# Bias set-up before the recurrence: bias layout in DRAM, the constants that spread it, the first-step banks, and the order of the start-up work on all five engines

A Trainium2 kernel in raw Bass, reviewed for correctness before it was run.

## The reference

~~~python
import numpy as np
import jax
import jax.numpy as jnp
def _softmax(x, axis=-1):
    return jax.nn.softmax(x, axis=axis)
def _gelu(x):
    return jax.nn.gelu(x, approximate=True)
def _silu(x):
    return jax.nn.silu(x)
def _sigmoid(x):
    return jax.nn.sigmoid(x)
def _layernorm(x, axis=-1, eps=1e-05):
    m = jnp.mean(x, axis=axis, keepdims=True)
    v = jnp.var(x, axis=axis, keepdims=True)
    return (x - m) / jnp.sqrt(v + eps)
def _scatter_add(tgt, idx, src, axis=0):
    return tgt.at[idx].add(src)
def _segment_sum(src, seg, n):
    return jax.ops.segment_sum(src, seg, n)
kernel_name = 'mk_cond_resid_d2_seqx_r4_4a3a72'
def setup_inputs(seed: int=0):
    np.random.seed(seed)
    _w = jnp.asarray
    def _rec_inputs():
        import jax
        import jax.numpy as jnp
        _rk = jax.random.key(seed)
        x = -1.394e-06 + 0.9999 * jax.random.normal(jax.random.fold_in(_rk, 1), (32, 64, 512), jnp.float32)
        _lenS = 64 - jax.random.randint(jax.random.fold_in(_rk, 7), (32,), 0, max(1, 64 // 4) + 1, jnp.int32)
        _lenS2 = 64 - jax.random.randint(jax.random.fold_in(_rk, 8), (32,), 0, max(1, 64 // 4) + 1, jnp.int32)
        cond_2048 = -0.00499425 + 1.0058 * jax.random.normal(jax.random.fold_in(_rk, 11), (32, 512), jnp.float32)
        return (x, cond_2048)
    x, cond_2048 = _rec_inputs()
    def _L0_cond_setup():
        import jax, jax.numpy as jnp
        import numpy as np
        B, T, D = (16, 128, 512)
        key = jax.random.key(seed)
        k0, k1, k2, k3 = jax.random.split(key, 4)
        scale = 1.0 / np.sqrt(D)
        return {'initial_state': jax.random.normal(k0, (B, D), jnp.float32), 'inputs': jax.random.normal(k1, (B, T, D), jnp.float32), 'W_ih': jax.random.normal(k2, (D, 3 * D), jnp.float32) * scale, 'W_hh': jax.random.normal(k3, (D, 3 * D), jnp.float32) * scale, 'b_ih': jnp.zeros((3 * D,), jnp.float32), 'b_hh': jnp.zeros((3 * D,), jnp.float32)}
    _L0_cond_all = _L0_cond_setup()
    _L0_cond_in = {k: v for k, v in _L0_cond_all.items() if k in ('W_ih', 'W_hh', 'b_ih', 'b_hh')}
    del _L0_cond_all
    def _L1_cond_setup():
        import jax, jax.numpy as jnp
        import numpy as np
        NUM_BLOCKS = 8
        NUM_LAYERS = 4
        EPS = 1e-06
        key = jax.random.key(seed)
        ks = jax.random.split(key, 6)
        B, S, H = (4, 1024, 512)
        inputs = jax.random.normal(ks[0], (B, S, H), dtype=jnp.float32)
        query_vectors = jax.random.normal(ks[1], (NUM_LAYERS, H), dtype=jnp.float32) * 0.01
        lim = float(np.sqrt(6.0 / (H + H)))
        Wk = jax.random.uniform(ks[2], (H, H), minval=-lim, maxval=lim, dtype=jnp.float32)
        Wo = jax.random.uniform(ks[3], (H, H), minval=-lim, maxval=lim, dtype=jnp.float32)
        rms_weight = jnp.ones((H,), dtype=jnp.float32)
        ln_gamma = jnp.ones((H,), dtype=jnp.float32)
        ln_beta = jnp.zeros((H,), dtype=jnp.float32)
        return {'inputs': inputs, 'layer_idx': 1, 'rms_weight': rms_weight, 'query_vectors': query_vectors, 'Wk': Wk, 'Wo': Wo, 'ln_gamma': ln_gamma, 'ln_beta': ln_beta}
    _L1_cond_all = _L1_cond_setup()
    _L1_cond_in = {k: v for k, v in _L1_cond_all.items() if k in ('rms_weight', 'Wk', 'Wo', 'ln_gamma', 'ln_beta')}
    del _L1_cond_all
    return {'x': x, 'cond_2048': cond_2048, 'L0_cond_W_ih': _L0_cond_in['W_ih'], 'L0_cond_W_hh': _L0_cond_in['W_hh'], 'L0_cond_b_ih': _L0_cond_in['b_ih'], 'L0_cond_b_hh': _L0_cond_in['b_hh'], 'L1_cond_rms_weight': _L1_cond_in['rms_weight'], 'L1_cond_Wk': _L1_cond_in['Wk'], 'L1_cond_Wo': _L1_cond_in['Wo'], 'L1_cond_ln_gamma': _L1_cond_in['ln_gamma'], 'L1_cond_ln_beta': _L1_cond_in['ln_beta']}
def reference(x, cond_2048, L0_cond_W_ih, L0_cond_W_hh, L0_cond_b_ih, L0_cond_b_hh, L1_cond_rms_weight, L1_cond_Wk, L1_cond_Wo, L1_cond_ln_gamma, L1_cond_ln_beta):
    import jax
    import jax.numpy as jnp
    def _L0_cond_ref(initial_state, inputs, W_ih, W_hh, b_ih, b_hh):
        import jax, jax.numpy as jnp
        import numpy as np
        B, T, D = (16, 128, 512)
        def cell(h, x):
            gi = x @ W_ih + b_ih
            gh = h @ W_hh + b_hh
            i_r, i_z, i_n = jnp.split(gi, 3, axis=-1)
            h_r, h_z, h_n = jnp.split(gh, 3, axis=-1)
            r = jax.nn.sigmoid(i_r + h_r)
            z = jax.nn.sigmoid(i_z + h_z)
            n = jnp.tanh(i_n + r * h_n)
            h_new = (1.0 - z) * n + z * h
            return (h_new, h_new)
        xs = jnp.swapaxes(inputs, 0, 1)
        _, hs = jax.lax.scan(cell, initial_state, xs)
        return jnp.swapaxes(hs, 0, 1)
    def _L1_cond_ref(inputs, layer_idx, rms_weight, query_vectors, Wk, Wo, ln_gamma, ln_beta):
        import jax, jax.numpy as jnp
        import numpy as np
        NUM_BLOCKS = 8
        NUM_LAYERS = 4
        EPS = 1e-06
        B, S, H = inputs.shape
        block_size = max(1, S // NUM_BLOCKS)
        n_blocks = S // block_size
        block_repr = inputs.reshape(B, n_blocks, block_size, H).sum(axis=2)
        keys = jnp.einsum('bnh,kh->bnk', block_repr, Wk)
        rms = jnp.sqrt(jnp.mean(keys * keys, axis=-1, keepdims=True) + EPS)
        keys = keys / rms * rms_weight
        q = query_vectors[layer_idx]
        scores = jnp.einsum('bnh,h->bn', keys, q)
        attn = jax.nn.softmax(scores, axis=-1)
        attended = jnp.einsum('bn,bnh->bh', attn, block_repr)
        attended = jnp.broadcast_to(attended[:, None, :], (B, S, H))
        proj = jnp.einsum('bsh,kh->bsk', attended, Wo)
        x = inputs + proj
        mu = jnp.mean(x, axis=-1, keepdims=True)
        var = jnp.mean((x - mu) ** 2, axis=-1, keepdims=True)
        out = (x - mu) / jnp.sqrt(var + EPS) * ln_gamma + ln_beta
        return out
    x = x + _L0_cond_ref(cond_2048, x, L0_cond_W_ih, L0_cond_W_hh, L0_cond_b_ih, L0_cond_b_hh)
    x = x + _L1_cond_ref(x, 1, L1_cond_rms_weight, cond_2048, L1_cond_Wk, L1_cond_Wo, L1_cond_ln_gamma, L1_cond_ln_beta)
    return x
_drawn_inputs = setup_inputs
def setup_inputs(seed=0):
    import zlib
    import numpy as np
    out = dict(_drawn_inputs(seed))
    spreads = {'L0_cond_b_ih': (0.0, 0.1),
     'L0_cond_b_hh': (0.0, 0.1),
     'L1_cond_rms_weight': (1.0, 0.2),
     'L1_cond_ln_gamma': (1.0, 0.2),
     'L1_cond_ln_beta': (0.0, 0.1)}
    factors = {}
    for name, (base, spread) in spreads.items():
        noise = np.random.default_rng([zlib.crc32(name.encode()), seed]).standard_normal(out[name].shape)
        drawn = base * np.exp(spread * noise) if base else spread * noise
        out[name] = jnp.asarray(drawn.astype(out[name].dtype))
    for name, factor in factors.items():
        out[name] = (out[name] * factor).astype(out[name].dtype)
    return out
~~~

## The kernel before

This version passed the check below.

Parts that the change does not touch are left out, as marked.

~~~python
from contextlib import ExitStack
import concourse.bass as bass
from concourse import mybir
F32 = mybir.dt.float32
F32R = mybir.dt.float32r
ALU = mybir.AluOpType
ACT = mybir.ActivationFunctionType
AX = mybir.AxisListType
B, T, D = 32, 64, 512
P = 128
NJ = D // P
G3 = 3 * P
Q = P // B
NQ = T // Q
S = 8
NB = T // S
NI = NQ // Q
EPS = 1e-6
def gru_block_attention(nc, x_tok_d, x_t_d, cond_d, w_ih_d, w_hh_d, bias_d, recs_d, rows_d, wk_t_d,
                        wo_t_d, out):
    ctx = ExitStack()
    with ctx:
        def sb(name, shape, dt=F32):
            return ctx.enter_context(nc.sbuf_tensor(name, shape, dt))
        def pb(name):
            return ctx.enter_context(nc.psum_tensor(name, [P, 512], F32))
        def sem(name):
            return ctx.enter_context(nc.semaphore(name))
# ... lines 29 to 34 left out
        x1t = sb("x1t", [P, NQ, NJ, P])
        gcx = sb("gcx", [P, NQ, D])
        xt_hi = sb("xt_hi", [P, NJ, P], F32R)
        xt_lo = sb("xt_lo", [P, NJ, P], F32R)
# ... lines 39 to 47 left out
        ident = sb("ident", [P, P])
        same_b = sb("same_b", [P, P])
        tok_of_b = sb("tok_of_b", [P, P])
        step_of_tok = sb("step_of_tok", [P, Q])
# ... lines 52 to 64 left out
        s2_tok = sb("s2_tok", [P, NQ])
        s2_steps = sb("s2_steps", [P, NQ, Q])
        s2 = sb("s2", [P, NQ])
        wo_sum = sb("wo_sum", [P, NJ])
        key_ss, key_dot = sb("key_ss", [P, 2]), sb("key_dot", [P, 2])
        key_rms, score = sb("key_rms", [P, 2]), sb("score", [P, 2])
        score_n = sb("score_n", [P, 2, NJ])
        end = w_hh[:].rearrange("p k n -> p (k n)")
        small, probs = end[:, 27 * P:27 * P + 17], end[:, 27 * P + 17:27 * P + 17 + NB - 1]
        last_key, top, share = small[:, 0:2], small[:, 2:4], small[:, 4:6]
        last_var, last_rms, neg_max, prob_sum, top_max, denom = (small[:, c:c + 1] for c in range(6, 12))
        cp_sums, cp_const, inv, inv_d = small[:, 12:14], small[:, 14:15], small[:, 15:16], small[:, 16:17]
        att_first, att_t, cp, cp_t, cp_sq, cp_beta = (end[:, c * P:(c + 1) * P] for c in range(6))
        gcp_own, gcp_all, cross_own, rstd_of, stats_trash = (end[:, c * P:(c + 4) * P] for c in range(6, 26, 4))
        cross, var, rstd, rstd_tok, s2c = (end[:, 26 * P + c * NQ:26 * P + (c + 1) * NQ] for c in range(5))
        keys_wq, b_of_tok, last_hs, last_part = b_in[:, 0:D], b_in[:, D:D + P], b_in[:, D + P:D + 2 * P], b_in[:, D + 2 * P:D + 3 * P]
        gmask = b_in[:, 2 * D:3 * D].rearrange("p (j u) -> p j u", j=NJ)
        w_stage = gcx[:, 0:12, :].rearrange("p q n -> p (q n)").rearrange("p (k n) -> p k n", k=NJ)
        bias_rows, bias_rec = gcx[0:2 * NJ, 12, :], gcx[:, 13, :]
        zeros, own_rows, rms_tok = gcx[:, 14, 0:P], gcx[0:2 * NJ, 14, P:2 * P], gcx[:, 15, :]
        gates_ps, keys_ps = pb("gates_ps"), pb("keys_ps")
        gi_ps = [pb("gi_ps0"), pb("gi_ps1")]
        small_ps, third_ps, fourth_ps = pb("small_ps"), pb("third_ps"), pb("fourth_ps")
        first_ps = [pb("first_ps"), keys_ps, third_ps, fourth_ps]
        b_in_ps = [gi_ps[0], gi_ps[1], small_ps, gates_ps]
        out_ps = [first_ps[0], third_ps, small_ps, gi_ps[1], gates_ps, gi_ps[0]]
        cross_ps = [keys_ps, gi_ps[0], keys_ps]
        parts_i = [(0,), (1,), (2, 3)]
        w_ih_in = [sem(f"w_ih_in{k}") for k in range(NJ)]
        w_hh_in = [sem(f"w_hh_in{k}") for k in range(NJ)]
        bias_in, consts_in, wk_in, wo_in, h0_in, x_first_in = (
            sem("bias_in"), sem("consts_in"), sem("wk_in"), sem("wo_in"), sem("h0_in"),
            sem("x_first_in"))
        x_t_in, x_tok_in, h_tok_in = sem("x_t_in"), sem("x_tok_in"), sem("h_tok_in")
        gi_moved = [sem("gi_moved0"), sem("gi_moved1")]
        zeros_made, own_made, made = sem("zeros_made"), sem("own_made"), sem("made")
        warmed, pe_warmed, bias_laid, bias_kept, first_laid, first_seeded, b_in_laid = (
            sem("warmed"), sem("pe_warmed"), sem("bias_laid"), sem("bias_kept"), sem("first_laid"),
            sem("first_seeded"), sem("b_in_laid"))
        wq_ready, beta_turned, gmask_made, step_made = (
            sem("wq_ready"), sem("beta_turned"), sem("gmask_made"), sem("step_made"))
        w_hi_ready, w_lo_ready, b_in_ready = sem("w_hi_ready"), sem("w_lo_ready"), sem("b_in_ready")
        x_hi_ready, x_lo_ready = sem("x_hi_ready"), sem("x_lo_ready")
        gi_done, gi_tok_ready = sem("gi_done"), sem("gi_tok_ready")
# ... lines 109 to 143 left out
        def gi_cols(j):
            return slice(j * G3, (j + 1) * G3)
        def gates_bank(t):
            return first_ps[t] if isinstance(t, int) and t < Q else gates_ps
        def by_step(tile):
            return tile.rearrange("p (c t) -> p c t", t=Q)
        def x1t_of(quad):
            return x1t[:, quad] if isinstance(quad, int) else x1t[:, bass.ds(quad, 1)].rearrange("p o k c -> p (o k) c")
        def gcx_of(quad):
            return gcx[:, quad] if isinstance(quad, int) else gcx[:, bass.ds(quad, 1)].rearrange("p o n -> p (o n)")
        def column(tile, quad):
            return tile[:, quad:quad + 1] if isinstance(quad, int) else tile[:, bass.ds(quad, 1)]
        def spread_rstd(eng, part):
            owns = parts_i[part]
            cols, size = slice(owns[0] * Q, (owns[-1] + 1) * Q), len(owns)
            mask = tok_of_b[:].rearrange("p (b t) -> p b t", t=Q)[:, None].broadcast_to([P, size, B, Q])
            scale = rstd[:, cols].rearrange("p (i t) -> p i t", i=size)[:, :, None].broadcast_to([P, size, B, Q])
            eng.tensor_tensor(rstd_of[:, owns[0] * P:(owns[-1] + 1) * P].rearrange("p (i b t) -> p i b t", i=size, t=Q),
                              mask, scale, ALU.mult).then_inc(rstd_spread, 1)
        block = ctx.enter_context(nc.Block())
        @block.sync
        def _(sp):
# ... lines 166 to 222 left out
            for j in range(NJ):
                sp.dma_start(recs[j * B:(j + 1) * B].rearrange("p c u -> p (c u)"),
                             recs_d[j:j + 1, :].broadcast_to([B, 4 * P])).then_inc(consts_in, 16)
            sp.dma_start(tok_consts[:].rearrange("p c n -> p (c n)"), rows_d[None, 0:2 * D].broadcast_to([P, 2 * D])
                         ).then_inc(consts_in, 16)
            sp.dma_start(rms_tok, rows_d[None, 2 * D:].broadcast_to([P, D])).then_inc(consts_in, 16)
            move_gi(0, -1)
            sp.wait_ge(w_lo_ready, NJ)
            sp.wait_ge(gates_ready, 1)
            steps(0, first=True)
            with sp.Fori(1, NB - 1) as i:
                steps(i)
            steps(NB - 1, last=True)
            for j in range(NJ):
                if j == 0:
                    sp.wait_ge(h_ready, 3 * T)
                    sp.wait_ge(x1_ready, NQ - 1)
                sp.dma_start(h_tok[:, j * P:(j + 1) * P], hist[j * B:(j + 1) * B, Q:S, :]).then_inc(h_tok_in, 16)
            for quad in range(NQ):
                sp.wait_ge(out_ready, quad + 1)
                sp.dma_start(out[:, quad, :], gcx[:, quad, :]).then_inc(out_stored, 16)
            sp.wait_ge(out_stored, 16 * NQ)
        @block.gpsimd
        def _(pool):
            pool.memset(own_rows, 0.0).then_inc(own_made, 1)
            own = own_rows.rearrange("p (j b) -> p j b", j=NJ)
            for half_ in range(2):
                pool.wait_ge(own_made, 1 + half_)
                pool.affine_select(out=own, in_=own, compare_op=ALU.not_equal, fill=1.0, base=-NJ * half_,
                                   pattern=[[-1, NJ], [0, B]], channel_multiplier=1).then_inc(own_made, 1)
            pool.memset(ident[:], 0.0).then_inc(made, 1)
            pool.memset(same_b[:], 0.0).then_inc(made, 1)
            pool.memset(tok_of_b[:], 0.0).then_inc(made, 1)
            pool.memset(own_n[:], 0.0).then_inc(made, 1)
            pool.memset(half[:], -0.5).then_inc(made, 1)
            pool.memset(key_ss[:], 0.0).then_inc(made, 1)
            pool.memset(key_dot[:], 0.0).then_inc(made, 1)
            pool.wait_ge(made, 7)
            pool.affine_select(out=ident[:], in_=ident[:], compare_op=ALU.not_equal, fill=1.0, base=0,
                               pattern=[[-1, P]], channel_multiplier=1).then_inc(made, 1)
            for g in range(NJ):
                rows = slice(g * B, (g + 1) * B)
                v = same_b[rows, :].rearrange("p (j b) -> p j b", j=NJ)
                w = tok_of_b[rows, :].rearrange("p (b t) -> p b t", t=Q)
                pool.wait_ge(made, 8 + 3 * g)
                pool.affine_select(out=v, in_=v, compare_op=ALU.not_equal, fill=1.0, base=0,
                                   pattern=[[0, NJ], [-1, B]], channel_multiplier=1).then_inc(made, 1)
                pool.wait_ge(made, 9 + 3 * g)
                pool.affine_select(out=w, in_=w, compare_op=ALU.not_equal, fill=1.0, base=0,
                                   pattern=[[-1, B], [0, Q]], channel_multiplier=1).then_inc(made, 1)
                pool.wait_ge(made, 10 + 3 * g)
                pool.memset(own_n[rows, g:g + 1], 1.0).then_inc(made, 1)
            def save_block(nb):
                wait(pool, br_ready, nb + 1)
                pool.tensor_copy(br_all[:, bass.ds(nb * P, P)], br_cur[:])
                pool.tensor_copy(br_t[:, :, bass.ds(nb * B, B)],
                                 br_turned[:].rearrange("p (k b) -> p k b", k=NJ)).then_inc(br_saved, 1)
            with pool.Fori(1, NB) as i:
                save_block(i - 1)
            pool.wait_ge(gi_tok_ready, T - Q)
            pool.tensor_tensor(gmask, gamma_rec[:, None, :].broadcast_to([P, NJ, P]),
                               own_n[:, :, None].broadcast_to([P, NJ, P]), ALU.mult).then_inc(gmask_made, 1)
            pool.wait_ge(key_var_ready, 1)
            pool.tensor_tensor(key_rms[:], key_ss[:], half[:, 0:2], ALU.pow).then_inc(key_rms_ready, 1)
            pool.wait_ge(last_var_ready, 1)
            pool.tensor_tensor(last_rms, last_var, half[:, 0:1], ALU.pow).then_inc(last_rms_ready, 1)
        @block.scalar
        def _(act):
            def split_x(quad):
                wait(act, x_t_in, quad * 16)
                wait(act, gi_done, (quad - 1) * Q)
                act.activation(xt_hi[:], x1t_of(quad), ACT.Copy).then_inc(x_hi_ready, 1)
            def keep_b_in(j):
                act.activation(b_in[:, gi_cols(j)], b_in_ps[j][:, 0:G3], ACT.Copy).then_inc(b_in_ready, 1)
            act.dma_start(bias_rows, bias_d).then_inc(bias_in, 16)
            act.wait_ge(zeros_made, 1)
            act.activation(scalar_warm[:], zeros[:, 0:1], ACT.Sigmoid).then_inc(warmed, 1)
            for k in range(NJ):
                if k == NJ - 1:
                    act.wait_ge(pe_warmed, Q + 1)
                    split_x(1)
                    act.wait_ge(b_in_laid, NJ)
                    keep_b_in(0)
                act.wait_ge(w_ih_in[k], 16)
                act.activation(w_ih_hi[:, k, :], w_stage[:, k, :], ACT.Copy).then_inc(w_hi_ready, 1)
            for j in range(1, NJ):
                keep_b_in(j)
            act.wait_ge(first_seeded, Q)
            act.activation(bhh_n[:], bias_rec[:, 3 * P:], ACT.Copy)
            def seed_n():
                act.activation(gates_ps[:, 3 * P:], bhh_n[:], ACT.Copy).then_inc(seeded, 1)
            def seed_rz(i, s, t):
                if s % Q == 0:
                    for tok in range(2):
                        wait(act, gi_moved[tok], (i * 2 + s // Q) * 32)
                first = (s % Q) * G3
                act.activation(gates_ps[:, P:3 * P], gi[:, (s // Q) % 2, first + P:first + G3], ACT.Copy
                               ).then_inc(seeded, 1)
            def square_keys(group):
                rows = slice(0, (4 - group) * B)
                act.wait_ge(keys_ready, group + 1)
                act.activation(third_ps[rows, :], gi_ps[group][rows, :], ACT.Square,
                               accum_out=key_ss[rows, group:group + 1]).then_inc(key_sq_ready, 1)
            def token_stats(quad, trash=third_ps[:]):
                wait(act, x1_ready, quad + 1)
                act.activation(trash, gcx_of(quad), ACT.Copy, scale=-1.0 / D, accum_out=column(x_mean, quad)
# ... lines 329 to 355 left out
            def move_s2(first, quads, bank, col):
                for g in range(NJ):
                    rows = slice(g * B, (g + 1) * B)
                    v = bank[rows, col:col + quads * Q].rearrange("p (i g t) -> p i g t", g=Q, t=Q)[:, :, g, :]
                    ins = act.activation(s2[rows, first:first + quads].rearrange("p (i t) -> p i t", t=Q), v,
                                         ACT.Copy, scale=1.0 / D)
                ins.then_inc(s2_moved, 1)
            def step(i, s, peeled=False, last=False):
# ... lines 364 to 367 left out
                if seeds:
                    wait(act, rh_ready, t + 1)
                    seed_n()
                for number, c in enumerate((slice(0, B), slice(B, P))):
                    wait(act, n_pre_ready[number], t + 1)
                    act.activation(n[:, c], n[:, c], ACT.Tanh).then_inc(n_ready, 1)
# ... lines 374 to 393 left out
                if last and s == 4:
                    act.wait_ge(mask_laid, 1)
                    act.activation(b_of_tok, small_ps[:, 0:P], ACT.Copy).then_inc(mask_ready, 1)
                if last and s == 5:
                    add_beta(NQ - 2)
# ... lines 399 to 425 left out
            def root(part):
                owns = parts_i[part]
                cols = slice(owns[0] * Q, (owns[-1] + 1) * Q)
                act.wait_ge(var_ready, part + 1)
                act.activation(rstd[:, cols], var[:, cols], ACT.Sqrt).then_inc(std_ready, 1)
# ... lines 431 to 446 left out
        def _(pe):
# ... lines 448 to 462 left out
            def keys(group, part):
                if part == 0:
                    pe.wait_ge(gi_tok_ready, T - 1 - Q + group)
                    pe.wait_ge(wk_in, 16)
                    pe.wait_ge(br_saved, (4, NB - 1)[group])
                rows = slice(0, (4 - group) * B)
                for k in range(part * 2, part * 2 + 2):
                    mm = pe.matmul(gi_ps[group][rows, :], br_t[:, k, group * P:group * P + (4 - group) * B],
                                   wk_t[:, k, :], start=(k == 0), stop=(k == NJ - 1))
                if part == 1:
                    mm.then_inc(keys_ready, 1)
            def step(i, s, first=False, last=False):
# ... lines 475 to 478 left out
                for k in range(NJ):
# ... lines 480 to 483 left out
                    for j in range(NJ):
                        mm = pe.matmul(gates_bank(t)[j * B:(j + 1) * B, P:], before[:, k * B:(k + 1) * B],
                                       chunk(w_hh, k, j), start=False, stop=(k == NJ - 1), skip_group_check=True)
                mm.then_inc(gates_ready, 1)
                if not (last and t + 5 >= T):
                    gi_chunk(t + 5, s + 5, i * 2 + (s + 5) // Q)
                if last and 3 <= s < S - 1:
                    keys((s - 3) // 2, (s - 3) % 2)
                if last and s == 3:
                    pe.matmul(small_ps[:, 0:P], tok_of_b[0:B, :], same_b[0:B, :], start=True, stop=True
                              ).then_inc(mask_laid, 1)
                if last and s == 5:
                    pe.wait_ge(s2_split, 1)
                    pe.wait_ge(mask_ready, 1)
                    lay_s2(0, NQ - Q, small_ps, P)
            def lay_s2(first, quads, bank, col):
                pe.matmul(bank[:, col:col + quads * Q], b_of_tok,
                          s2_steps[:, first:first + quads, :].rearrange("p q t -> p (q t)"), start=True, stop=True
                          ).then_inc(s2_laid, 1)
            pe.wait_ge(zeros_made, 2)
            for t in (1, 3, 2, 0):
                pe.matmul(first_ps[t][:], xt_hi[:, 0, :], xt_hi[:], start=True, stop=True).then_inc(pe_warmed, 1)
            def keep_warm(times):
                for _ in range(times):
                    mm = pe.matmul(gates_ps[:], xt_hi[:, 0, :], xt_hi[:], start=True, stop=True)
                return mm
            keep_warm(1)
            pe.wait_ge(own_made, 3)
            pe.wait_ge(bias_in, 16)
            pe.matmul(small_ps[:], own_rows, bias_rows, start=True, stop=True).then_inc(bias_laid, 1)
            keep_warm(2).then_inc(pe_warmed, 1)
            pe.wait_ge(x_first_in, 16)
            for k in range(NJ):
                pe.wait_ge(w_ih_in[k], 16)
                for t in range(Q):
                    if k == 1:
                        pe.wait_ge(first_seeded, t + 1)
                    for j in range(NJ):
                        mm = pe.matmul(first_ps[t][j * B:(j + 1) * B, 0:G3], x1t[:, 0, k, t::Q],
                                       w_stage[:, k, gi_cols(j)], start=False, stop=False, skip_group_check=True)
                    if k == 0:
                        mm.then_inc(first_laid, 1)
                if k == 1:
                    pe.wait_ge(made, 8 + 3 * NJ)
                    for j in range(NJ):
                        rows = slice(j * B, (j + 1) * B)
                        pe.matmul(b_in_ps[j][:], same_b[rows, :], bias_rec[rows, :], start=True, stop=True,
                                  tile_position=(j * B, 0)).then_inc(b_in_laid, 1)
            pe.wait_ge(w_hi_ready, NJ)
            pe.wait_ge(b_in_ready, 1)
            gi_chunk(Q, Q, 1, lo_last=True)
            pe.wait_ge(b_in_ready, NJ)
            for s in range(S):
                step(0, s, first=True)
            with pe.Fori(1, NB - 1) as i:
                for s in range(S):
                    step(i, s)
            for s in range(S):
                step(NB - 1, s, last=True)
            def lay_x1(quad):
                bank = out_ps[quad % len(out_ps)]
                if quad == NQ - 1:
                    pe.wait_ge(x1t_ready, NQ)
                if quad >= len(out_ps):
                    pe.wait_ge(out_ready, quad - len(out_ps) + 1)
                elif bank is gates_ps:
                    pe.wait_ge(gcp_kept, 1)
                elif bank is cross_ps[1]:
                    pe.wait_ge(cross_step, 4)
                v = bank[:].rearrange("p (j k u) -> p k j u", j=NJ, k=NJ)
                for k in range(NJ):
                    pe.matmul(v[:, k], x1t[:, quad, k, :], ident[:], is_transpose=True, start=(k == 0), stop=False,
                              skip_group_check=True)
            def recurrence_layout(dst, stationary, w):
                for k in range(NJ):
# ... lines 559 to 562 left out
            pe.wait_ge(score_ready, 1)
            pe.matmul(fourth_ps[:, 0:NB], same_b[:], score_n[:].rearrange("p h n -> p (h n)"),
                      start=True, stop=True).then_inc(scores_ps_ready, 1)
            pe.wait_ge(s2_moved, 1)
            pe.wait_ge(beta_added, NQ)
# ... lines 568 to 576 left out
            pe.wait_ge(probs_ready, 1)
            pe.matmul(fourth_ps[:, 0:2], same_b[:], last_key, start=True, stop=True).then_inc(last_sums_ready, 1)
            lay_x1(2)
            pe.wait_ge(att_t_ready, 1)
            recurrence_layout(gi_ps[0], att_t, wo_t).then_inc(first_proj_ready, 1)
            lay_x1(3)
            for _ in range(2):
                pe.matmul(keys_ps[:], xt_hi[:, 0, :], w_ih_hi[:, 0, 0:D], start=True, stop=True)
            def cross_sums(part, i, ks=range(NJ)):
                bank, col = cross_ps[part], parts_i[part].index(i) * P
                for k in ks:
                    for g in range(Q):
                        mm = pe.matmul(bank[g * B:(g + 1) * B, col:col + P], cp_t[:, k * B:(k + 1) * B],
                                       x1t[:, i * Q + g, k, :], start=(k == 0), stop=(k == NJ - 1),
                                       skip_group_check=True)
                if i == parts_i[part][-1] and k == NJ - 1:
                    mm.then_inc(cross_laid, 1)
            def lay_rstd(part):
                pe.wait_ge(rstd_spread, part + 1)
                for i in parts_i[part]:
                    mm = pe.matmul(fourth_ps[:, P + i * Q:P + (i + 1) * Q], rstd_of[:, i * P:(i + 1) * P],
                                   own_n[:], start=True, stop=True, skip_group_check=True)
                mm.then_inc(rstd_laid, 1)
            def add_gcp(i, gs=range(Q)):
                pe.wait_ge(gcp_kept, 1)
                for g in gs:
                    rows = slice(g * B, (g + 1) * B)
                    pe.matmul(out_ps[(i * Q + g) % len(out_ps)][:], rstd_of[rows, i * P:(i + 1) * P],
                              gcp_all[rows, :], start=False, stop=True, skip_group_check=True,
                              tile_position=(g * B, 0)).then_inc(u_laid, 1)
            pe.wait_ge(cp_t_ready, 1)
            cross_sums(0, 0)
            pe.wait_ge(cp_squared, 1)
            pe.wait_ge(cp_beta_ready, 2)
            pe.matmul(fourth_ps[:, 0:2], same_b[:], cp_sums, start=True, stop=True).then_inc(cp_summed, 1)
            pe.wait_ge(gcp_ready, 1)
            pe.matmul(gates_ps[:], same_b[:], gcp_own, start=True, stop=True).then_inc(gcp_laid, 1)
            cross_sums(1, 1)
            pe.wait_ge(cp_const_ready, 1)
# ... lines 616 to 643 left out
        def _(dve):
# ... lines 645 to 689 left out
            def keys_dot(group):
# ... lines 691 to 694 left out
                dve.tensor_tensor_reduce(keys_wq[rows, :], gi_ps[group][rows, :], wq[rows, :], 1.0, 0.0, ALU.mult,
                                         ALU.add, key_dot[rows, group:group + 1]).then_inc(key_dot_ready, 1)
            def score_keys():
                dve.wait_ge(key_rms_ready, 1)
# ... lines 699 to 701 left out
                dve.tensor_tensor(score_n[:], score[:, :, None].broadcast_to([P, 2, NJ]),
                                  own_n[:, None, :].broadcast_to([P, 2, NJ]), ALU.mult).then_inc(score_ready, 1)
            def step(i, s, peeled=False, last=False):
                t = i * S + s
# ... lines 706 to 727 left out
                if last and s == S - 1:
                    dve.wait_ge(scores_ps_ready, 1)
                    dve.tensor_reduce(neg_max, fourth_ps[:, 0:NB - 1], AX.X, ALU.max, negate=True
                                      ).then_inc(max_ready, 1)
                wait(dve, n_ready, t * 2 + 2)
# ... lines 733 to 740 left out
                if peeled and s == 0:
                    dve.wait_ge(b_in_ready, 1)
                    keep_gi(Q, Q)
                if peeled and s < Q - 1:
                    dve.wait_ge(b_in_ready, s + 2)
                if tt == 0 and not (peeled and s < Q):
                    wait(dve, x1t_ready, quad)
# ... lines 748 to 753 left out
                if peeled and s == 2:
                    dve.wait_ge(consts_in, 16 * (NJ + 2))
                    dve.tensor_tensor(wq, wq, rms_tok, ALU.mult).then_inc(wq_ready, 1)
                    dve.tensor_tensor(wq_rec, wq_rec, rms_rec, ALU.mult).then_inc(wq_ready, 1)
                if peeled and s == 3:
# ... lines 759 to 788 left out
                    dve.tensor_scalar(key_ss[:], key_ss[:], 1.0 / D, EPS, ALU.mult, ALU.add
                                      ).then_inc(key_var_ready, 1)
                    dve.wait_ge(pre_step, 3)
                    dve.tensor_tensor(last_part, last_part, last_hs, ALU.add).then_inc(pre_step, 1)
            def split_s2(first, end_):
                dve.wait_ge(step_made, 1)
                dve.wait_ge(s2_ready, end_)
                dve.tensor_tensor(s2_steps[:, first:end_, :], s2_tok[:, first:end_, None].broadcast_to([P, end_ - first, Q]),
                                  step_of_tok[:, None, :].broadcast_to([P, end_ - first, Q]), ALU.mult
                                  ).then_inc(s2_split, 1)
            def split_w(k):
                dve.wait_ge(w_hi_ready, k + 1)
                dve.tensor_tensor(w_ih_lo[:, k, :], w_stage[:, k, :], w_ih_hi[:, k, :].bitcast(F32),
                                  ALU.subtract).then_inc(w_lo_ready, 1)
            dve.memset(zeros, 0.0).then_inc(zeros_made, 1)
            dve.wait_ge(zeros_made, 1)
            dve.tensor_copy(xt_hi[:], zeros[:, None, :].broadcast_to([P, NJ, P])).then_inc(zeros_made, 1)
            dve.wait_ge(bias_laid, 1)
            dve.tensor_copy(bias_rec, small_ps[:]).then_inc(bias_kept, 1)
            dve.wait_ge(bias_kept, 1)
            for t in range(Q):
                dve.wait_ge(first_laid, t + 1)
                dve.tensor_tensor(first_ps[t][:], first_ps[t][:], bias_rec, ALU.add).then_inc(first_seeded, 1)
            split_w(0)
            split_w(1)
            split_x(1)
            split_w(2)
            split_w(3)
            dve.wait_ge(h0_in, 16)
            for c in parts:
                dve.transpose(turned[:, S - 1, c], hist[:, S - 1, c]).then_inc(ht_ready, 1)
            for s in range(S):
                step(0, s, peeled=True)
            with dve.Fori(1, NB - 1) as i:
                for s in range(S):
                    step(i, s)
            for s in range(S):
                step(NB - 1, s, last=True)
            dve.wait_ge(ht_ready, 3 * T + 3)
            dve.wait_ge(pre_step, 4)
            dve.wait_ge(br_saved, NB - 1)
            dve.tensor_tensor(br_turned[:], last_part, turned[:, S - 1, :], ALU.add).then_inc(turned_ready, 1)
            dve.tensor_scalar(top[:, 0:1], neg_max, -1.0, None, ALU.mult).then_inc(top_step, 1)
            def att_block(nb):
                dve.wait_ge(att_step, nb)
                dve.scalar_tensor_tensor(out=att_first, in0=br_all[:, nb * P:(nb + 1) * P], scalar=probs[:, nb:nb + 1],
                                         in1=att_first, op0=ALU.mult, op1=ALU.add).then_inc(att_step, 1)
            dve.wait_ge(probs_ready, 1)
            dve.tensor_scalar(att_first, br_all[:, 0:P], probs[:, 0:1], None, ALU.mult).then_inc(att_step, 1)
            att_block(1)
            dve.wait_ge(last_keys_ready, 1)
# ... lines 840 to 853 left out
            dve.wait_ge(top_step, 3)
            dve.tensor_scalar(top, top, top_max[:, 0:1], None, ALU.subtract).then_inc(top_step, 1)
            dve.wait_ge(share_ready, 1)
            dve.wait_ge(last_proj_ready, 1)
            dve.tensor_scalar(cp, gates_ps[:, 0:P], share[:, 1:2], None, ALU.mult).then_inc(cp_step, 1)
            dve.wait_ge(denom_step, 1)
            dve.reciprocal(inv, denom).then_inc(denom_step, 1)
# ... lines 861 to 868 left out
            dve.wait_ge(cp_beta_ready, 1)
            dve.tensor_scalar(cp_sums[:, 1:2], cp_sums[:, 1:2], inv, None, ALU.mult).then_inc(cp_beta_ready, 1)
            dve.tensor_scalar(inv_d, inv, 1.0 / D, None, ALU.mult).then_inc(denom_step, 1)
            dve.wait_ge(gmask_made, 1)
            dve.tensor_tensor(gcp_own.rearrange("p (j u) -> p j u", j=NJ), gmask,
                              cp[:, None, :].broadcast_to([P, NJ, P]), ALU.mult).then_inc(gcp_ready, 1)
            def add_const(first, end_):
                dve.wait_ge(cp_const_ready, 1)
                dve.tensor_scalar(s2c[:, first:end_], s2[:, first:end_], cp_const[:, 0:1], None, ALU.add
                                  ).then_inc(s2c_ready, 1)
            def cross_own_sums(part):
                owns = parts_i[part]
                cols = slice(owns[0] * Q, (owns[-1] + 1) * Q)
                size = len(owns)
                own = cross_own[:, 0:size * P]
                dve.wait_ge(cross_laid, part + 1)
                wait(dve, cross_step, 2 * part)
                dve.scalar_tensor_tensor(out=own.rearrange("p (i c) -> p i c", i=size),
                                         in0=cross_ps[part][:, 0:size * P].rearrange("p (i c) -> p i c", i=size),
                                         scalar=2.0, in1=tok_of_b[:, None, :].broadcast_to([P, size, P]),
                                         op0=ALU.mult, op1=ALU.mult).then_inc(cross_step, 1)
                dve.wait_ge(cross_step, 2 * part + 1)
                dve.tensor_reduce(cross[:, cols].rearrange("p (i t) -> p i t", i=size),
                                  own.rearrange("p (i b t) -> p i t b", i=size, t=Q), AX.X, ALU.add
                                  ).then_inc(cross_step, 1)
            def cross_part(part):
                cols = slice(parts_i[part][0] * Q, (parts_i[part][-1] + 1) * Q)
                dve.wait_ge(cross_step, 2 * part + 2)
                dve.wait_ge(s2c_ready, (1, 1, 2)[part])
                dve.scalar_tensor_tensor(out=var[:, cols], in0=cross[:, cols], scalar=inv_d, in1=s2c[:, cols],
                                         op0=ALU.mult, op1=ALU.add).then_inc(var_ready, 1)
            def inverse(part):
                owns = parts_i[part]
                cols = slice(owns[0] * Q, (owns[-1] + 1) * Q)
                dve.wait_ge(std_ready, part + 1)
                dve.reciprocal(rstd[:, cols], rstd[:, cols]).then_inc(rstd_ready, 1)
                dve.wait_ge(rstd_ready, part + 1)
            def finish(quad):
                dve.wait_ge(gcx_ready, quad + 1)
                dve.wait_ge(u_laid, quad + 1)
                dve.wait_ge(rstd_kept, (1, 2, 3, 3)[quad // Q])
                dve.scalar_tensor_tensor(out=gcx[:, quad, :], in0=gcx[:, quad, :], scalar=rstd_tok[:, quad:quad + 1],
                                         in1=out_ps[quad % len(out_ps)][:], op0=ALU.mult, op1=ALU.add
                                         ).then_inc(out_ready, 1)
# ... lines 913 to 945 left out
def kernel(**inputs):
    import numpy as _np
    import concourse.bacc as _bacc
    from concourse import mybir as _mybir
    from concourse.bass_utils import run_bass_kernel_spmd as _run
    nc = _bacc.Bacc("TRN2", target_bir_lowering=False, num_devices=1)
    x, cond = inputs["x"], inputs["cond_2048"]
    def by_chunk(a, gates):
        return a.reshape(-1, 3, NJ, P)[:, list(gates)].transpose(0, 2, 1, 3)
    b_hh = by_chunk(inputs["L0_cond_b_hh"], (0, 1, 2))[0]
    b_ih = by_chunk(inputs["L0_cond_b_ih"], (2, 0, 1)).reshape(NJ, G3)
    rms, gamma, beta = (inputs[f"L1_cond_{name}"] for name in ("rms_weight", "ln_gamma", "ln_beta"))
    laid_out = {
        "x_tok": x.reshape(B, NQ, Q, D).transpose(0, 2, 1, 3).reshape(P, NQ, D),
        "x_t": x.reshape(B, NQ, Q, NJ, NJ, B).transpose(3, 5, 1, 4, 0, 2).reshape(P, NQ * NJ, P),
        "cond": cond.reshape(B, NJ, P).transpose(1, 0, 2).reshape(P, P),
        "w_ih": by_chunk(inputs["L0_cond_W_ih"], (2, 0, 1)).reshape(D, 3 * D), "w_hh": inputs["L0_cond_W_hh"],
        "bias": _np.concatenate([
            _np.concatenate([b_ih, _np.zeros_like(b_ih[:, 0:P])], axis=1),
            _np.concatenate([_np.zeros_like(b_ih[:, 0:P]), b_hh[:, 0], b_hh[:, 1], b_hh[:, 2]], axis=1)], axis=0),
        "recs": _np.concatenate([a.reshape(NJ, P) for a in (gamma, beta, cond[1], rms)], axis=1),
        "rows": _np.concatenate([gamma, cond[1], rms]),
        "wk_t": inputs["L1_cond_Wk"].transpose(1, 0), "wo_t": inputs["L1_cond_Wo"].transpose(1, 0),
    }
    for name in ("w_ih", "w_hh", "wk_t", "wo_t"):
        w = laid_out[name]
        laid_out[name] = w.reshape(NJ, NJ, B, w.shape[1]).transpose(1, 0, 2, 3).reshape(w.shape)
    arrays, args = {}, []
    for name, a in laid_out.items():
        a = _np.ascontiguousarray(a)
        arrays[f"in_{name}_dram"] = a
        args.append(nc.dram_tensor(f"in_{name}_dram", a.shape, _mybir.dt.from_np(a.dtype), kind="ExternalInput").ap())
    args.append(nc.dram_tensor("out_dram", (P, NQ, D), F32, kind="ExternalOutput").ap())
    gru_block_attention(nc, *args)
    r = _run(nc, [arrays], core_ids=[0])
    got = r.results[0]["out_dram"].reshape(B, Q, NQ, D)
    return _np.ascontiguousarray(got.transpose(0, 2, 1, 3)).reshape(B, T, D)
~~~

## The change

The change shortens the start-up before the GRU recurrence. The bias arrives as a full 128-row array, with the two bias rows of chunk `j` at the head of its 32-partition group. A block-diagonal mask and a tile of ones then give both the recurrence layout and the per-token layout `b_in` directly from `bias_rows`. The fourth first-step bank receives its bias straight from the matmul, so the Vector engine seeds three banks instead of four. ScalarE can evacuate `b_in` before it splits the weights, and TensorE no longer waits early for `same_b`.

~~~diff
--- before.py
+++ after.py
@@ -79,10 +79,10 @@
         cross, var, rstd, rstd_tok, s2c = (end[:, 26 * P + c * NQ:26 * P + (c + 1) * NQ] for c in range(5))
         keys_wq, b_of_tok, last_hs, last_part = b_in[:, 0:D], b_in[:, D:D + P], b_in[:, D + P:D + 2 * P], b_in[:, D + 2 * P:D + 3 * P]
         gmask = b_in[:, 2 * D:3 * D].rearrange("p (j u) -> p j u", j=NJ)
         w_stage = gcx[:, 0:12, :].rearrange("p q n -> p (q n)").rearrange("p (k n) -> p k n", k=NJ)
-        bias_rows, bias_rec = gcx[0:2 * NJ, 12, :], gcx[:, 13, :]
-        zeros, own_rows, rms_tok = gcx[:, 14, 0:P], gcx[0:2 * NJ, 14, P:2 * P], gcx[:, 15, :]
+        bias_rows, bias_rec = gcx[:, 12, :], gcx[:, 13, :]
+        zeros, own_rows, ones, rms_tok = (gcx[:, 14, 0:P], gcx[:, 14, P:2 * P], gcx[:, 14, 2 * P:3 * P], gcx[:, 15, :])
         gates_ps, keys_ps = pb("gates_ps"), pb("keys_ps")
         gi_ps = [pb("gi_ps0"), pb("gi_ps1")]
         small_ps, third_ps, fourth_ps = pb("small_ps"), pb("third_ps"), pb("fourth_ps")
         first_ps = [pb("first_ps"), keys_ps, third_ps, fourth_ps]
@@ -244,13 +244,13 @@
             sp.wait_ge(out_stored, 16 * NQ)
         @block.gpsimd
         def _(pool):
             pool.memset(own_rows, 0.0).then_inc(own_made, 1)
-            own = own_rows.rearrange("p (j b) -> p j b", j=NJ)
-            for half_ in range(2):
-                pool.wait_ge(own_made, 1 + half_)
-                pool.affine_select(out=own, in_=own, compare_op=ALU.not_equal, fill=1.0, base=-NJ * half_,
-                                   pattern=[[-1, NJ], [0, B]], channel_multiplier=1).then_inc(own_made, 1)
+            pool.memset(ones, 1.0).then_inc(own_made, 1)
+            pool.wait_ge(own_made, 1)
+            for j in range(NJ):
+                rows = slice(j * B, (j + 1) * B)
+                pool.memset(own_rows[rows, rows], 1.0).then_inc(own_made, 1)
             pool.memset(ident[:], 0.0).then_inc(made, 1)
             pool.memset(same_b[:], 0.0).then_inc(made, 1)
             pool.memset(tok_of_b[:], 0.0).then_inc(made, 1)
             pool.memset(own_n[:], 0.0).then_inc(made, 1)
@@ -296,19 +296,18 @@
                 act.activation(b_in[:, gi_cols(j)], b_in_ps[j][:, 0:G3], ACT.Copy).then_inc(b_in_ready, 1)
             act.dma_start(bias_rows, bias_d).then_inc(bias_in, 16)
             act.wait_ge(zeros_made, 1)
             act.activation(scalar_warm[:], zeros[:, 0:1], ACT.Sigmoid).then_inc(warmed, 1)
+            act.wait_ge(b_in_laid, NJ)
+            for j in range(NJ):
+                keep_b_in(j)
             for k in range(NJ):
                 if k == NJ - 1:
-                    act.wait_ge(pe_warmed, Q + 1)
+                    act.wait_ge(pe_warmed, Q)
                     split_x(1)
-                    act.wait_ge(b_in_laid, NJ)
-                    keep_b_in(0)
                 act.wait_ge(w_ih_in[k], 16)
                 act.activation(w_ih_hi[:, k, :], w_stage[:, k, :], ACT.Copy).then_inc(w_hi_ready, 1)
-            for j in range(1, NJ):
-                keep_b_in(j)
-            act.wait_ge(first_seeded, Q)
+            act.wait_ge(bias_kept, 1)
             act.activation(bhh_n[:], bias_rec[:, 3 * P:], ACT.Copy)
             def seed_n():
                 act.activation(gates_ps[:, 3 * P:], bhh_n[:], ACT.Copy).then_inc(seeded, 1)
             def seed_rz(i, s, t):
@@ -500,40 +499,39 @@
                 pe.matmul(bank[:, col:col + quads * Q], b_of_tok,
                           s2_steps[:, first:first + quads, :].rearrange("p q t -> p (q t)"), start=True, stop=True
                           ).then_inc(s2_laid, 1)
             pe.wait_ge(zeros_made, 2)
-            for t in (1, 3, 2, 0):
+            for t in (1, 2, 0):
                 pe.matmul(first_ps[t][:], xt_hi[:, 0, :], xt_hi[:], start=True, stop=True).then_inc(pe_warmed, 1)
             def keep_warm(times):
                 for _ in range(times):
                     mm = pe.matmul(gates_ps[:], xt_hi[:, 0, :], xt_hi[:], start=True, stop=True)
                 return mm
-            keep_warm(1)
-            pe.wait_ge(own_made, 3)
+            keep_warm(2).then_inc(pe_warmed, 1)
+            pe.wait_ge(own_made, 2 + NJ)
             pe.wait_ge(bias_in, 16)
-            pe.matmul(small_ps[:], own_rows, bias_rows, start=True, stop=True).then_inc(bias_laid, 1)
-            keep_warm(2).then_inc(pe_warmed, 1)
+            pe.matmul(first_ps[Q - 1][:], own_rows, bias_rows, start=True, stop=True).then_inc(bias_laid, 1)
+            for j in range(NJ):
+                rows = slice(j * B, (j + 1) * B)
+                pe.matmul(b_in_ps[j][:], ones[rows, :], bias_rows[rows, :], start=True, stop=True,
+                          tile_position=(j * B, 0)).then_inc(b_in_laid, 1)
             pe.wait_ge(x_first_in, 16)
             for k in range(NJ):
                 pe.wait_ge(w_ih_in[k], 16)
                 for t in range(Q):
-                    if k == 1:
+                    if k == 0 and t == Q - 1:
+                        pe.wait_ge(bias_kept, 1)
+                    if k == 1 and t < Q - 1:
                         pe.wait_ge(first_seeded, t + 1)
                     for j in range(NJ):
                         mm = pe.matmul(first_ps[t][j * B:(j + 1) * B, 0:G3], x1t[:, 0, k, t::Q],
                                        w_stage[:, k, gi_cols(j)], start=False, stop=False, skip_group_check=True)
-                    if k == 0:
+                    if k == 0 and t < Q - 1:
                         mm.then_inc(first_laid, 1)
-                if k == 1:
-                    pe.wait_ge(made, 8 + 3 * NJ)
-                    for j in range(NJ):
-                        rows = slice(j * B, (j + 1) * B)
-                        pe.matmul(b_in_ps[j][:], same_b[rows, :], bias_rec[rows, :], start=True, stop=True,
-                                  tile_position=(j * B, 0)).then_inc(b_in_laid, 1)
             pe.wait_ge(w_hi_ready, NJ)
-            pe.wait_ge(b_in_ready, 1)
+            pe.wait_ge(b_in_ready, NJ)
             gi_chunk(Q, Q, 1, lo_last=True)
-            pe.wait_ge(b_in_ready, NJ)
+            pe.wait_ge(made, 8 + 3 * NJ)
             for s in range(S):
                 step(0, s, first=True)
             with pe.Fori(1, NB - 1) as i:
                 for s in range(S):
@@ -803,11 +801,11 @@
             dve.memset(zeros, 0.0).then_inc(zeros_made, 1)
             dve.wait_ge(zeros_made, 1)
             dve.tensor_copy(xt_hi[:], zeros[:, None, :].broadcast_to([P, NJ, P])).then_inc(zeros_made, 1)
             dve.wait_ge(bias_laid, 1)
-            dve.tensor_copy(bias_rec, small_ps[:]).then_inc(bias_kept, 1)
+            dve.tensor_copy(bias_rec, first_ps[Q - 1][:]).then_inc(bias_kept, 1)
             dve.wait_ge(bias_kept, 1)
-            for t in range(Q):
+            for t in range(Q - 1):
                 dve.wait_ge(first_laid, t + 1)
                 dve.tensor_tensor(first_ps[t][:], first_ps[t][:], bias_rec, ALU.add).then_inc(first_seeded, 1)
             split_w(0)
             split_w(1)
@@ -960,10 +958,11 @@
         "x_t": x.reshape(B, NQ, Q, NJ, NJ, B).transpose(3, 5, 1, 4, 0, 2).reshape(P, NQ * NJ, P),
         "cond": cond.reshape(B, NJ, P).transpose(1, 0, 2).reshape(P, P),
         "w_ih": by_chunk(inputs["L0_cond_W_ih"], (2, 0, 1)).reshape(D, 3 * D), "w_hh": inputs["L0_cond_W_hh"],
         "bias": _np.concatenate([
-            _np.concatenate([b_ih, _np.zeros_like(b_ih[:, 0:P])], axis=1),
-            _np.concatenate([_np.zeros_like(b_ih[:, 0:P]), b_hh[:, 0], b_hh[:, 1], b_hh[:, 2]], axis=1)], axis=0),
+            _np.concatenate([b_ih, _np.zeros_like(b_ih[:, 0:P])], axis=1)[:, None],
+            _np.concatenate([_np.zeros_like(b_ih[:, 0:P]), b_hh[:, 0], b_hh[:, 1], b_hh[:, 2]], axis=1)[:, None],
+            _np.zeros((NJ, B - 2, D), _np.float32)], axis=1).reshape(P, D),
         "recs": _np.concatenate([a.reshape(NJ, P) for a in (gamma, beta, cond[1], rms)], axis=1),
         "rows": _np.concatenate([gamma, cond[1], rms]),
         "wk_t": inputs["L1_cond_Wk"].transpose(1, 0), "wo_t": inputs["L1_cond_Wo"].transpose(1, 0),
     }
~~~

## The check

The check is the build for the chip, then a run in the instruction-level simulator with its race detector on. The run must end, and the outputs must be finite and agree with the reference within bounds. The ways it can end:

A. it passes
B. a data race: two accesses to the same memory (SBUF, PSUM or DRAM) that nothing orders, a PSUM bank conflict among them
C. a semaphore race: a wait that different increments can meet, or an increment or clear that is not ordered with a wait and can change what the wait sees
D. deadlock or hang: instructions wait on each other for ever, whether the build finds the cycle, the simulator stops, or the run times out
E. NaN or inf turns up in an output or on the way
F. wrong values: finite, but they differ from the reference by more than the check allows
G. a read of memory that was never written or still holds another tile's data, or an access out of bounds
H. the build refuses the kernel: no space, an operand or instruction that the hardware rules do not allow, or a check of the builder such as low-precision accumulation
I. the chip stops the program with an error

## The review, before the run

**Values.** The new `bias` concatenates along axis 1 into (4, 32, 512) and reshapes to (128, 512). Row 32j is `[b_ih, 0]`, row 32j+1 is `[0, b_hh]`, and the other 30 rows of the group are zero. `own_rows` has ones in `own_rows[rows, rows]`, so `own_rows.T @ bias_rows` sums group j onto partitions 32j to 32j+31, as the old eight-row mask did. `ones[rows, :].T @ bias_rows[rows, :]` places the sum of chunk j on all 128 partitions. The old `same_b` product of `bias_rec` gave the same numbers. The added terms are zeros, so fp32 accuracy is unchanged.

**`first_ps[3]` (`fourth_ps`).** It no longer gets a zeroing warm-up matmul. Its first write is the bias matmul with `start=True` over 128 partitions and 512 columns, so data and written-bits cover the bank. The later `start=False` matmuls add onto the bias, including columns `3 * P:`, which `step` uses for the n gate. DVE reads the bank after `bias_laid`. PE next writes it behind `if k == 0 and t == Q - 1: pe.wait_ge(bias_kept, 1)`. At k = 1 no wait is needed, because DVE does not touch the bank in between.

**`first_ps[0..2]`.** The warm-up loop `(1, 2, 0)` still zeroes these three. `first_laid` and `first_seeded` now reach 3, and every visible wait asks for at most 3. The old ScalarE wait for `first_seeded` = 4 became `bias_kept`, which is the real producer of `bias_rec` for `bhh_n`.

**`b_in_ps` banks (gi0, gi1, small, gates).** PE writes them after its own `keep_warm` on `gates_ps`, in PE order. ScalarE reads after `b_in_laid` = 4. PE next writes a gi bank after `pe.wait_ge(b_in_ready, NJ)`, which is stronger than the old wait for 1. ScalarE seeds `gates_ps` itself after its own read. Meanwhile PE and DVE work on first, keys, third and fourth, so no bank is shared.

**Counts.**
- `own_made`: 1 + 1 + 4 = 6, and PE waits for `2 + NJ` = 6.
- `pe_warmed`: three matmuls plus one `keep_warm` = 4, and ScalarE waits for `Q` = 4 before overwriting `xt_hi`. No warm-up read of `xt_hi` follows that increment.
- `made`: 7 + 1 + 12 = 20, and PE waits for `8 + 3 * NJ` = 20.

**Pool order.** `pool.wait_ge(own_made, 1)` is issued with two memsets outstanding. Both are on Pool and complete in order, so value 1 means that the zeroing of `own_rows` is done. Other engines' counters are already read this way in the passing version, such as `w_hi_ready` and `first_laid`. The four block memsets are disjoint and start at partitions 0, 32, 64 and 96.

**Moved `made` wait.** It now follows `gi_chunk(Q, ...)` but precedes every `step`. Anything learned through `gates_ready` still covers `ident`, `same_b`, `tok_of_b` and `own_n`. The body of `gi_chunk` is not shown; its role is x times W_ih, which needs none of these constants.

**SBUF reuse.** `zeros`, `own_rows` and `ones` are disjoint 128-column ranges of `gcx[:, 14]`. `bias_rows` now fills all partitions of `gcx[:, 12]`, beyond `w_stage` (0 to 11). PE reads `own_rows`, `ones` and `bias_rows` before step 0, and SP waits for `gates_ready` 1 before its block steps. The `bhh_n` read of `gcx[:, 13]` is ordered against later loads no worse than before.

**Deadlock.** ScalarE now waits early for `b_in_laid`. That needs `zeros_made`, `own_made` and `bias_in`, and ScalarE issues the bias DMA first. PE's wait for `bias_kept` needs only `bias_laid`, which PE has already issued. There is no cycle.

**Build.** The row-tiled matmuls keep K = 32 with `tile_position=(j * B, 0)`, and their operands start on the same partitions. The DMA shapes match at [128, 512].

The place that deserves the least trust is the partial `own_made` wait on Pool, followed by ordering that depends on the omitted parts.

A 0.89, B 0.04, C 0.02, D 0.01, E 0.005, F 0.015, G 0.01, H 0.01, I 0.00

Forecast: A

## The result

The version failed with a data race.

~~~text
RaceCondition: Serialization hazard (Pool instruction with Q7 core 2 writing SBUF partitions 32-47 then Pool instruction with Q7 core 0 writing SBUF partitions 32-47): the earlier instruction is Pool instruction #6 and engine Pool is only synchronized with Pool instructions through #5 when the current instruction issues; two Q7 cores both reading, or both writing, the same 16 SBUF partitions at the same time can corrupt data and hang the Pool engine (seen on trn2 hardware). Make the Pool engine wait for the earlier instruction's completion before it issues the current one.
Earlier instruction:
I-281 :  PL Memset out=[dt.float32@gcx_set+7424:[[8192, 128], [1, 128]]] mode=Const constant=1065353216  update:S[own_made]++1
Current instruction:
I-284 :  PL Memset out=[dt.float32@gcx_set+269472:[[8192, 32], [1, 32]]] mode=Const constant=1065353216  update:S[own_made]++1
~~~

## The repair

A later version passed the same check. Against the failing version:

~~~diff
--- before.py
+++ after.py
@@ -240,22 +240,23 @@
                 sp.dma_start(h_tok[:, j * P:(j + 1) * P], hist[j * B:(j + 1) * B, Q:S, :]).then_inc(h_tok_in, 16)
             for quad in range(NQ):
                 sp.wait_ge(out_ready, quad + 1)
                 sp.dma_start(out[:, quad, :], gcx[:, quad, :]).then_inc(out_stored, 16)
             sp.wait_ge(out_stored, 16 * NQ)
         @block.gpsimd
         def _(pool):
             pool.memset(own_rows, 0.0).then_inc(own_made, 1)
             pool.memset(ones, 1.0).then_inc(own_made, 1)
-            pool.wait_ge(own_made, 1)
+            pool.wait_ge(own_made, 2)
             for j in range(NJ):
                 rows = slice(j * B, (j + 1) * B)
                 pool.memset(own_rows[rows, rows], 1.0).then_inc(own_made, 1)
+            pool.wait_ge(own_made, 2 + NJ)
             pool.memset(ident[:], 0.0).then_inc(made, 1)
             pool.memset(same_b[:], 0.0).then_inc(made, 1)
             pool.memset(tok_of_b[:], 0.0).then_inc(made, 1)
             pool.memset(own_n[:], 0.0).then_inc(made, 1)
             pool.memset(half[:], -0.5).then_inc(made, 1)
             pool.memset(key_ss[:], 0.0).then_inc(made, 1)
             pool.memset(key_dot[:], 0.0).then_inc(made, 1)
             pool.wait_ge(made, 7)
             pool.affine_select(out=ident[:], in_=ident[:], compare_op=ALU.not_equal, fill=1.0, base=0,
~~~

## Which parts matter

Each of these was run through the same check:

- only the part of the repair at lines 249 to 249 (from `pool.wait_ge(own_made, 1)`) of the failing version: failed with a data race, as before
- only the part of the repair at lines 253 to 253 (from `pool.memset(ident[:], 0.0).then_inc(made, 1)`) of the failing version: failed with a data race, as before

## Why

**The fault.** The new Pool start-up issues these in order:

- `pool.memset(own_rows, 0.0).then_inc(own_made, 1)`
- `pool.memset(ones, 1.0).then_inc(own_made, 1)`
- `pool.wait_ge(own_made, 1)`
- four times `pool.memset(own_rows[rows, rows], 1.0).then_inc(own_made, 1)`

Nothing waits for the `ones` memset before the block memsets start.

**Which instructions the tool names.** A row of `gcx` holds `NQ * D` = 8192 elements.

- The earlier offset is 7424 = 14 * 512 + 256 over 128 partitions, which is `ones`.
- The current offset is 269472 = 32 * 8192 + 7328, and 7328 = 14 * 512 + 128 + 32. With 32 partitions and 32 columns, this is `own_rows[32:64, 32:64]`, the block of `j` = 1.

The bytes are disjoint: columns 7424 to 7551 against 7328 to 7359. The hazard concerns which Q7 core serves which partitions.

**How the cores cross.** The message has core 2 writing partitions 32-47 for the 128-partition memset and core 0 writing the same partitions for the block. So the cores are dealt out from the instruction's start partition. A 32-partition memset that starts at partition 32 is served by core 0 (32-47) and core 1 (48-63).

For `j` = 0 the blocks fall on cores 0 and 1 at partitions 0-31, as in the full memset, so nothing crosses. The first crossing is at `j` = 1, as reported. Pool is "only synchronized with Pool instructions through #5", which is the `own_rows` zeroing that value 1 covers. `ones` is #6. Core 2 may still be writing 32-47 when core 0 starts there.

**A second crossing of the same kind.** After the blocks comes `pool.memset(ident[:], 0.0)` over 128 partitions, with no wait. By the same mapping its core 2 writes 32-47, where core 0 may still be writing block 1. Blocks 2 and 3 cross in the same way. Between the blocks themselves nothing crosses, because cores 0 and 1 move to other partitions each time.

**The repair.** `pool.wait_ge(own_made, 2)` holds the blocks until both full memsets are done. `pool.wait_ge(own_made, 2 + NJ)` counts all 1 + 1 + 4 = 6 increments, so every block is done before `ident` and the full-width memsets after it.

The runs of parts decide that both lines are needed. With the first line alone the kernel still fails with a data race, which fits the blocks-to-`ident` crossing. With the second alone it fails too, which fits the unchanged `ones` pair. Both are real waits on completion, so they remove the overlap and do not merely quiet the check.

The repair touches nothing else. The bias layout, `first_ps`, `b_in_ps`, the ScalarE order and PE's wait on `2 + NJ` stand as they were and have nothing to do with the failure.

**Why the earlier version passed.** Its `own_rows` covered 8 partitions from 0, all served by core 0 in both numberings. Its quadrant-wise Pool instructions in the `for g in range(NJ)` loop each stood behind a wait on `made`.

**Not settled.** The messages of the two partial runs are not printed, so the pairs behind those two failures are inferred. The deal of cores from the start partition is read from this one message.

## On a chip

The tool message says that two Q7 cores writing the same 16 partitions at once can corrupt data and hang the Pool engine, and that this was seen on trn2 hardware. The Trainium skill's "GPSIMD Engine Reference" supports part of the cause: consecutive Pool instructions are no barrier between the Q7 cores, though the harm it measured is a stale read, not this pair of writes. It gives core k the partitions 16k to 16k+15, under which this pair would not cross, so the deal from the start partition rests on the tool message alone. No chip run of this kernel is shown, so how often it would do harm here is open.

## The review in hindsight

The step that fell short is under "Pool order": "The four block memsets are disjoint and start at partitions 0, 32, 64 and 96." That is true of the blocks among themselves. But disjoint bytes were taken to be enough, and the start partitions were listed without asking which Q7 core serves them. An earlier sentence there, "Both are on Pool and complete in order", answered only for the zeroing of `own_rows`. The tool credits that wait, but `ones` was left in flight and its partitions were not compared with those of the blocks. The step from the blocks to `ident` was not examined at all.

The code held a clue. In the loop over `g`, `pool.wait_ge(made, 10 + 3 * g)` stands before `pool.memset(own_n[rows, g:g + 1], 1.0)`. That memset shares no bytes with the `affine_select` it waits for, and the zeroing of `own_n` is already covered by `pool.wait_ge(made, 7)`. So shared bytes do not explain that wait, which serialises Pool instructions on part of the partitions. The new block memsets are of the same kind and dropped that discipline.

The review did name "the partial `own_made` wait on Pool" as the place of least trust, yet gave B only 0.04. Its accounts of the banks and counters were not contradicted by any run.

## What to carry to other kernels

When Pool work mixes full-height instructions with instructions that start at partition 32, 64 or 96, compare the cores that serve each partition group, not only the bytes. In this run the cores were dealt out from the start partition, so disjoint columns still raced. Put a wait on completion both before the first shifted instruction and after the last one, counting every outstanding increment; here either wait alone still failed. Make the same comparison between shifted instructions whose partition ranges overlap. Program order on Pool does not replace these waits, as the Trainium skill's "GPSIMD Engine Reference" says of its cores.
